# A change to a kernel

A Trainium2 kernel in raw Bass. Each change is traced through the code before it is run; then its result is given, and at the end why.

## The inputs

From the reference program:

~~~python
kernel_name = 'mk_vit_tower_postln_d1_tok_img768_r4_305197'
~~~

The reference program's inputs, by name, type and shape:

~~~text
x: float32 [32, 3, 96, 96]
L0_tok_W_proj: float32 [768, 192]
L0_tok_ln1_g: float32 [768]
L0_tok_ln1_b: float32 [768]
L0_tok_ln2_g: float32 [192]
L0_tok_ln2_b: float32 [192]
L0_attn_W_qkv: float32 [192, 576]
L0_attn_W_proj: float32 [192, 192]
L0_attn_b_proj: float32 [192]
L0_attn_temp: float32 [8, 1, 1]
L0_ffn_slot_params: float32 [192, 8, 4]
L0_ffn_scale: float32 []
L0_ffn_W_down: float32 [8, 192, 24]
L0_ffn_b_down: float32 [8, 24]
L0_ffn_W_up: float32 [8, 24, 192]
L0_ffn_b_up: float32 [8, 192]
~~~

## The kernel

This version passes the check below. Parts that the changes do not touch are left out, as marked.

~~~python
from contextlib import ExitStack
import numpy as np
import concourse.bass as bass
from concourse import mybir
F32 = mybir.dt.float32
ACT = mybir.ActivationFunctionType
ALU = mybir.AluOpType
AX = mybir.AxisListType
B, CH, IMG, PATCH = 32, 3, 96, 16
SIDE = IMG // PATCH
TOK = SIDE * SIDE
NTOK = B * TOK
D = 192
HEADS, DH = 8, D // 8
PD = CH * PATCH * PATCH
KC = PD // 128
GI = 3
NG = (B + GI - 1) // GI
F = D // 2
NE, NP = 8, 4
SL = NE * NP
HID = D // 8
HB = ((0, 5), (5, NG))
NBI = 17
HS = 11
WIDE = {13: (0,), 14: (1, 2), 15: (3,), 16: (4,)}
NEG = -1.0e30
NQN = 2 * GI
NN = NQN + 2 * GI * DH
EPS_TOK, EPS_LN, EPS_L2 = 1e-6, 1e-5, 1e-6
P1 = 9
def at(stage, g, first=0):
    if first <= g < NG:
        stage(g)
def wide(s):
    return WIDE.get(s, ())
def batch(b):
    return HB[b][0] * GI, min(B, HB[b][1] * GI)
def images(g):
    return min(GI, B - g * GI)
def tokens(g):
    return images(g) * TOK
def build(nc, x, x_t, w_tok, ln1_g, ln1_b, ln2_g, ln2_b, g2col, b2col, w_qk, w_v, w_proj, b_proj, temp, slots, scale,
          w_down, b_down, w_up, b_up, ident_h, imgsel_h, negmask_h, out):
    ctx = ExitStack()
    with ctx:
        def sb(name, shape):
            return ctx.enter_context(nc.sbuf_tensor(name, shape, F32))
        def sem(name):
            return ctx.enter_context(nc.semaphore(name))
        ident = sb("ident", [128, 128])
        imgsel = sb("imgsel", [128, GI])
        negmask = sb("negmask", [128, GI * SL])
        g1 = sb("g1", [128, KC])
        b1 = sb("b1", [128, KC])
        wt = sb("wt", [128, KC, D])
        wg = sb("wg", [128, KC, D])
        wc = sb("wc", [128, KC, D])
        bw = sb("bw", [128, D])
        share = sb("share", [128, 128])
        g2 = sb("g2", [F, 2])
        b2 = sb("b2", [F, 2])
        g2row = sb("g2row", [128, D])
        b2row = sb("b2row", [128, D])
        bprow = sb("bprow", [128, D])
        wqk = sb("wqk", [F, 2, 2, HEADS, DH])
        wv = sb("wv", [F, 2, HEADS, 32])
        wp = sb("wp", [128, 2, D])
        tempc = sb("tempc", [128, 2])
        spraw = sb("spraw", [F, 2, NE, NP])
        spsq = sb("spsq", [F, 2, NE, NP])
        spn = sb("spn", [F, 2, NP])
        spe = sb("spe", [F, 2, NP])
        sp3 = sb("sp3", [F, 2, GI, NE, NP])
        scl = sb("scl", [F, 1])
        wd = sb("wd", [F, 2, NE, 32])
        bd = sb("bd", [128, 2])
        wu = sb("wu", [128, 2, D])
        bu = sb("bu", [GI * SL, D])
        mhalf = sb("mhalf", [128, 1])
        phalf = sb("phalf", [128, 8])
        NB = 4
        xs = sb("xs", [128, NB, PD])
        st1 = sb("st1", [128, 2, 2, 6])
        mv1 = sb("mv1", [128, NG, 2])
        var1 = sb("var1", [128, NG])
        rstd1 = sb("rstd1", [128, NG])
        y1 = sb("y1", [128, NB, D])
        xT = sb("xT", [128, KC * NTOK])
        st2 = sb("st2", [128, 2, 6])
        mv2 = sb("mv2", [128, NG, 2])
        var2 = sb("var2", [128, NG])
        rstd2 = sb("rstd2", [128, NG])
        z = sb("z", [128, NG, D])
        hT = sb("hT", [F, 2, NTOK])
        NK = 3
        qp = sb("qp", [128, NK, HEADS, 32])
        km = sb("km", [128, NK, GI, D])
        sq = sb("sq", [128, 2, 2, HEADS, 32])
        lnn = sb("lnn", [128, 2, NN])
        rn = sb("rn", [128, 2, NN])
        rqt = sb("rqt", [128, 2, 2, GI])
        NS = 4
        sc = sb("sc", [128, 2, 2, GI, DH])
        e2 = sb("e2", [128, NS, 2, GI, DH])
        mx = sb("mx", [128, NS, 2, GI])
        pr = sb("pr", [128, NS, 2, GI, 32])
        pc = sb("pc", [128, 2, 2 * GI, 32])
        vT = sb("vT", [128, 2, B, TOK + 1])
        NY = 3
        rden = sb("rden", [128, NY, 2, GI])
        yT = sb("yT", [128, NY, 2, GI, TOK])
        st3 = sb("st3", [128, 2, 6])
        mv3 = sb("mv3", [128, NG, 2])
        pw3 = sb("pw3", [128, NG, 2])
        r3 = sb("r3", [128, NG, 2])
        nrm3 = sb("nrm3", [128, NG])
        inv3 = sb("inv3", [128, NG])
        xn = sb("xn", [128, NG, D])
        NX = 3
        xnT = sb("xnT", [F, NX, 2, GI * TOK])
        lm = sb("lm", [128, NX, GI * SL])
        mC = sb("mC", [128, NX])
        mD = sb("mD", [128, NX])
        eC = sb("eC", [128, NX, GI * SL])
# ... lines 126 to 132 left out
        xt = sb("xt", [F, 2, B, NE, NP])
        hb = sb("hb", [128, 2, NBI * NP])
        uT = sb("uT", [F, NE * 2 * NBI * NP])
        NQ = 6
        yt = sb("yt", [GI * SL, NQ, D])
# ... lines 138 to 144 left out
        ps = ctx.enter_context(nc.psum_tensor("ps", [128, 8, 512], F32))
        def csp():
            return ps[:, 0, 0:D]
        def bwp():
            return ps[:, 1, 0:D]
        def tokp(g):
            return ps[0:tokens(g), 6 + g % 2, 0:D]
        def htp(g):
            return ps[0:F, 5, 0:2 * GI * TOK].rearrange("p (f n) -> p f n", f=2)[:, :, 0:tokens(g)]
        def qkp(g):
            return ps[0:tokens(g), 0, 0:2 * D]
        def vp(g):
            return ps[:, 1, 0:2 * GI * TOK].rearrange("p (m n) -> p m n", m=2)[:, :, 0:tokens(g)]
        def nrmp(g):
            return ps[:, 2, 0:NN]
        def nrmq(g):
            return ps[:, 2, 0:NQN].rearrange("p (m i) -> p m i", m=2)
        def nrmk(g):
            return ps[:, 2, NQN:NN].rearrange("p (m i e) -> p m i e", m=2, i=GI)
        def gramp(g):
            return ps[:, 3, 0:2 * GI * DH].rearrange("p (m i e) -> p m i e", m=2, i=GI)[:, :, 0:images(g), :]
        def yp(g):
            return ps[:, 4, 0:2 * GI * (TOK + 1)].rearrange("p (m i n) -> p m i n", m=2, i=GI)
        def prp(g):
            return ps[0:tokens(g), 4, 0:D]
        def xntp(g):
            return ps[0:F, 5, 0:2 * GI * TOK].rearrange("p (f n) -> p f n", f=2)[:, :, 0:tokens(g)]
        def lgp(g):
            return ps[0:tokens(g), 6, 0:images(g) * SL]
        def ltp(g):
            return ps[0:images(g) * SL, 6, 0:tokens(g)]
        def dp(g):
            return ps[0:tokens(g), 7, 0:images(g) * SL]
        def cp(g):
            return ps[0:images(g) * SL, 7, 128:128 + tokens(g)]
        def xtlp(g):
            return ps[0:F, 7, 0:2 * GI * SL].rearrange("p (f s) -> p f s", f=2)[:, :, 0:images(g) * SL]
        def hp(b, ni):
            return ps[:, 4 * b, 0:2 * ni * NP].rearrange("p (e i) -> p e i", e=2)
        def utp(ni):
            return ps[0:F, 0:4, 0:4 * ni * NP].rearrange("p j (f i e q) -> p j f i e q", f=2, e=2, q=NP)
        def widened(b):
            i0, i1 = batch(b)
            return uT[:, 0:2 * (i1 - i0) * SL].rearrange("p (f i j s) -> p f i j s", f=2, j=4, s=2 * NP)
        def ytp(g):
            return ps[0:images(g) * SL, g % 2, 0:D]
        def yop(g):
            return ps[0:tokens(g), 2 + g % 2, 0:D]
        x_in = [sem(f"x_in{g}") for g in range(NG)]
        xT_in = [sem(f"xT_in{g}") for g in range(NG)]
        ident_in = sem("ident_in")
        ln1_in = sem("ln1_in")
        wtok_in = sem("wtok_in")
        ln2_in = sem("ln2_in")
        wqkv_in = sem("wqkv_in")
        rows_in = sem("rows_in")
        masks_in = sem("masks_in")
        attn_in = sem("attn_in")
        slots_in = sem("slots_in")
        experts_in = sem("experts_in")
        out_done = [sem(f"out_done{i}") for i in range(NQ)]
        cleared = sem("cleared")
        rowsum_ready = sem("rowsum_ready")
        sp_sq = sem("sp_sq")
        sp_sum = sem("sp_sum")
        sp_root = sem("sp_root")
        sp_eps = sem("sp_eps")
        sp_inv = sem("sp_inv")
        sp_scaled = sem("sp_scaled")
        sp_ready = sem("sp_ready")
        share_set = sem("share_set")
        wg_ready = sem("wg_ready")
        csp_ready = sem("csp_ready")
        wc_ready = sem("wc_ready")
        bwp_ready = sem("bwp_ready")
        bw_ready = sem("bw_ready")
        st1_ready = sem("st1_ready")
        mv1_ready = sem("mv1_ready")
        var1_ready = sem("var1_ready")
        rstd1_ready = sem("rstd1_ready")
        y1_ready = sem("y1_ready")
        tokp_ready = sem("tokp_ready")
        st2_ready = sem("st2_ready")
        mv2_ready = sem("mv2_ready")
        var2_ready = sem("var2_ready")
        rstd2_ready = sem("rstd2_ready")
        n_ready = sem("n_ready")
        htp_ready = sem("htp_ready")
        hT_ready = sem("hT_ready")
        rmul_ready = sem("rmul_ready")
        r_ready = sem("r_ready")
        qkp_ready = sem("qkp_ready")
        sq_ready = sem("sq_ready")
        qk_ready = sem("qk_ready")
        nrmp_ready = sem("nrmp_ready")
        lnn_ready = sem("lnn_ready")
        rn_ready = sem("rn_ready")
        rqt_ready = sem("rqt_ready")
        gramp_ready = sem("gramp_ready")
        sc_ready = sem("sc_ready")
        e2_scaled = sem("e2_scaled")
        mx_ready = sem("mx_ready")
        e2_ready = sem("e2_ready")
        pr_ready = sem("pr_ready")
        pc_ready = sem("pc_ready")
        vp_ready = sem("vp_ready")
        v_ready = sem("v_ready")
        yp_ready = sem("yp_ready")
        rden_ready = sem("rden_ready")
        y_ready = sem("y_ready")
        prp_ready = sem("prp_ready")
        z_ready = sem("z_ready")
        st3_ready = sem("st3_ready")
        mv3_ready = sem("mv3_ready")
# ... lines 259 to 264 left out
        xntp_ready = sem("xntp_ready")
        xnT_ready = sem("xnT_ready")
        lgp_ready = sem("lgp_ready")
        lm_ready = sem("lm_ready")
# ... lines 269 to 297 left out
        def _(sp):
            def load_x(g):
                n = tokens(g)
                o = g * GI * TOK * KC
                sp.dma_start(xT[:, o:o + KC * n], x_t[:, o:o + KC * n]).then_inc(xT_in[g], 16)
                if g >= NB:
                    sp.wait_ge(st1_ready, g - NB + 1)
                sp.dma_start(xs[0:n, g % NB, :], x[g * GI * TOK:g * GI * TOK + n, :]).then_inc(x_in[g], 16)
            sp.dma_start(g1[:, :], ln1_g).then_inc(ln1_in, 16)
            sp.dma_start(b1[:, :], ln1_b).then_inc(ln1_in, 16)
            sp.dma_start(wt[:, :, :], w_tok.rearrange("(k p) e -> p k e", p=128)).then_inc(wtok_in, 16)
            load_x(0)
            sp.dma_start(ident[:, :], ident_h).then_inc(ident_in, 16)
            load_x(1)
            load_x(2)
            sp.dma_start(g2[:, :], g2col).then_inc(ln2_in, 16)
            sp.dma_start(b2[:, :], b2col).then_inc(ln2_in, 16)
            sp.dma_start(wqk[:, :, :, :, :].rearrange("p f j h d -> p f (j h d)"), w_qk).then_inc(wqkv_in, 16)
            sp.dma_start(wv[:, :, :, :].rearrange("p f h d -> p f (h d)"), w_v).then_inc(wqkv_in, 16)
            load_x(3)
            sp.dma_start(g2row[:, :], ln2_g.partition_broadcast(128)).then_inc(rows_in, 16)
            sp.dma_start(b2row[:, :], ln2_b.partition_broadcast(128)).then_inc(rows_in, 16)
            sp.dma_start(bprow[:, :], b_proj.partition_broadcast(128)).then_inc(rows_in, 16)
            sp.dma_start(imgsel[:, :], imgsel_h).then_inc(masks_in, 16)
            sp.dma_start(negmask[:, :], negmask_h).then_inc(masks_in, 16)
            sp.dma_start(tempc[:, :], temp).then_inc(attn_in, 16)
            sp.dma_start(wp[:, :, :], w_proj).then_inc(attn_in, 16)
            for g in range(4, NG):
                load_x(g)
            sp.dma_start(spraw[:, :, :, :].rearrange("p f n q -> p f (n q)"),
                         slots.rearrange("(f p) n q -> p f (n q)", f=2)).then_inc(slots_in, 16)
            sp.dma_start(scl[:, :], scale.broadcast_to([F, 1])).then_inc(slots_in, 16)
            sp.dma_start(wd[:, :, :, :].rearrange("p f n h -> p f (n h)"), w_down).then_inc(experts_in, 16)
            sp.dma_start(bd[:, :], b_down).then_inc(experts_in, 16)
            sp.dma_start(bu[:, :], b_up).then_inc(experts_in, 16)
            sp.dma_start(wu[:, :, :].rearrange("p e d -> p (e d)"), w_up).then_inc(experts_in, 16)
            ov = out.rearrange("b n d -> (b n) d")
            for g in range(NG):
                sp.wait_ge(o4_ready, g + 1)
                sp.dma_start(ov[g * GI * TOK:g * GI * TOK + tokens(g), :],
                             o4[0:tokens(g), g % NQ, :]).then_inc(out_done[g % NQ], 16)
            for i in range(NQ):
                sp.wait_ge(out_done[i], 16 * len(range(i, NG, NQ)))
        @block.tensor
        def _(pe):
            def offset():
                pe.wait_ge(ln1_in, 32)
                pe.wait_ge(wtok_in, 16)
                for kc in range(KC):
                    mm = pe.matmul(bwp(), b1[:, kc:kc + 1].broadcast_to([128, 128]), wt[:, kc, :],
                                   start=kc == 0, stop=kc == KC - 1)
                mm.then_inc(bwp_ready, 1)
            def column_means():
                pe.wait_ge(share_set, 1)
                for kc in range(KC):
                    pe.wait_ge(wg_ready, kc + 1)
                    mm = pe.matmul(csp(), share[:, :], wg[:, kc, :], start=kc == 0, stop=kc == KC - 1)
                mm.then_inc(csp_ready, 1)
            def token(g):
                n = tokens(g)
                o = g * GI * TOK * KC
                pe.wait_ge(xT_in[g], 16)
                if g >= 2:
                    pe.wait_ge(y1_ready, g - 1)
                for kc in range(KC):
                    mm = pe.matmul(tokp(g), xT[:, o + kc * n:o + (kc + 1) * n], wc[:, kc, :],
                                   start=kc == 0, stop=kc == KC - 1)
                mm.then_inc(tokp_ready, 1)
# ... lines 366 to 373 left out
            def qk(g):
                t0 = g * GI * TOK
                pe.wait_ge(hT_ready, g + 1)
                if g >= 1:
                    pe.wait_ge(qk_ready, g)
                for f in range(2):
                    mm = pe.matmul(qkp(g), hT[:, f, t0:t0 + tokens(g)],
                                   wqk[:, f, :, :, :].rearrange("p j h d -> p (j h d)"),
                                   start=f == 0, stop=f == 1)
                mm.then_inc(qkp_ready, 1)
            def norms(g):
                n, ni = tokens(g), images(g)
                pe.wait_ge(sq_ready, g + 1)
                if g >= 1:
                    pe.wait_ge(lnn_ready, g)
                for m in range(2):
                    for j in range(4):
                        pe.matmul(nrmq(g)[32 * j:32 * j + 32, m, 0:ni], sq[0:n, g % 2, 0, 4 * m + j, :],
                                  imgsel[0:n, 0:ni], start=True, stop=True, tile_position=(0, 32 * j))
                for i in range(ni):
                    for j in range(4):
                        mm = pe.matmul(nrmk(g)[32 * j:32 * j + 32, :, i, :],
                                       imgsel[0:n, i:i + 1].broadcast_to([n, 32]),
                                       sq[0:n, g % 2, 1, j::4, 0:DH], start=True, stop=True,
                                       tile_position=(0, 32 * j))
                mm.then_inc(nrmp_ready, 1)
            def gram(g):
                pe.wait_ge(qk_ready, g + 1)
                if g >= 1:
                    pe.wait_ge(e2_scaled, g)
                for m in range(2):
                    for j in range(4):
                        h = 4 * m + j
                        mm = pe.matmul(gramp(g)[32 * j:32 * j + 32, m, :, :], qp[0:tokens(g), g % NK, h, :],
                                       km[0:tokens(g), g % NK, 0:images(g), DH * h:DH * h + DH],
                                       start=True, stop=True, tile_position=(0, 32 * j))
                mm.then_inc(gramp_ready, 1)
            def values(g):
                t0 = g * GI * TOK
                if g >= 1:
# ... lines 414 to 419 left out
            def mix(g):
                pe.wait_ge(pc_ready, g + 1)
                pe.wait_ge(v_ready, g + 1)
                if g >= 1:
                    pe.wait_ge(z_ready, g)
                for m in range(2):
                    for i in range(images(g)):
                        for j in range(4):
                            r = slice(32 * j, 32 * j + 32)
                            mm = pe.matmul(yp(g)[r, m, i, :], pc[r, g % 2, GI * m + i, :], vT[r, m, g * GI + i, :],
                                           start=True, stop=True, tile_position=(32 * j, 32 * j))
                mm.then_inc(yp_ready, 1)
            def project(g):
                pe.wait_ge(y_ready, g + 1)
                for m in range(2):
                    mm = pe.matmul(prp(g), yT[:, g % NY, m, 0:images(g), :].rearrange("p i n -> p (i n)"),
                                   wp[:, m, :], start=m == 0, stop=m == 1)
                mm.then_inc(prp_ready, 1)
            def turn_xn(g):
                pe.wait_ge(xn_ready, g + 1)
                if g == 0:
                    pe.wait_ge(hT_ready, NG)
                if g >= 1:
                    pe.wait_ge(xnT_ready, g)
                for f in range(2):
                    mm = pe.transpose(xntp(g)[:, f, :], xn[0:tokens(g), g, f * F:(f + 1) * F],
                                      ident[0:tokens(g), 0:tokens(g)])
                mm.then_inc(xntp_ready, 1)
            def logits(g):
                pe.wait_ge(xnT_ready, g + 1)
                if g == 0:
                    pe.wait_ge(sp_ready, 1)
                    pe.wait_ge(y1_ready, NG)
                if g >= 1:
                    pe.wait_ge(eD_ready, g)
                for f in range(2):
                    mm = pe.matmul(lgp(g), xnT[:, g % NX, f, 0:tokens(g)],
                                   sp3[:, f, 0:images(g), :, :].rearrange("p i n q -> p (i n q)"),
                                   start=f == 0, stop=f == 1)
                mm.then_inc(lgp_ready, 1)
            def turn_l(g):
                pe.wait_ge(lm_ready, g + 1)
                pe.transpose(ltp(g), lm[0:tokens(g), g % NX, 0:images(g) * SL],
                             ident[0:tokens(g), 0:tokens(g)]).then_inc(ltp_ready, 1)
            def turn_dc(g):
                n, s = tokens(g), images(g) * SL
                pe.wait_ge(eD_scaled, g + 1)
                pe.wait_ge(eC_ready, g + 1)
                if g >= 1:
                    pe.wait_ge(xt_ready, g)
                pe.transpose(dp(g), eD[0:s, g % NX, 0:n], ident[0:s, 0:s])
                pe.transpose(cp(g), eC[0:n, g % NX, 0:s], ident[0:n, 0:n]).then_inc(dcp_ready, 1)
            def slot_in(g):
                pe.wait_ge(dm_ready, g + 1)
                pe.wait_ge(cT_ready, g + 1)
                for f in range(2):
                    mm = pe.matmul(xtlp(g)[:, f, :], xn[0:tokens(g), g, f * F:(f + 1) * F],
                                   dm[0:tokens(g), g % NX, 0:images(g) * SL], start=True, stop=True)
                mm.then_inc(xtlp_ready, 1)
            def hidden(b):
                i0, i1 = batch(b)
                pe.wait_ge(xt_ready, HB[b][1])
                if b == 0:
                    pe.wait_ge(qk_ready, NG)
                if b == 1:
                    pe.wait_ge(z_ready, NG)
                for n in range(NE):
                    j = n // 2
                    for f in range(2):
                        mm = pe.matmul(hp(b, i1 - i0)[32 * j:32 * j + 32, n % 2, :], wd[:, f, n, :],
                                       xt[:, f, i0:i1, n, :], start=f == 0, stop=f == 1,
                                       tile_position=(0, 32 * j))
                mm.then_inc(hp_ready, 1)
            def widen(b):
                i0, i1 = batch(b)
                pe.wait_ge(hb_ready, b + 1)
                if b == 0:
                    pe.wait_ge(v_ready, NG)
                    pe.wait_ge(lnn_ready, NG)
                    pe.wait_ge(e2_scaled, NG)
                if b >= 1:
                    pe.wait_ge(yt_ready, HB[b][0])
                    pe.wait_ge(z2_ready, HB[b][0])
                for e in range(2):
                    for f in range(2):
                        for j in range(4):
                            r = slice(32 * j, 32 * j + 32)
                            mm = pe.matmul(utp(i1 - i0)[:, j, f, :, e, :], wu[r, e, f * F:(f + 1) * F],
                                           hb[r, e, 0:(i1 - i0) * NP], start=True, stop=True,
                                           tile_position=(32 * j, 0))
                mm.then_inc(utp_ready, 1)
            def turn_u(g):
                b = sum(g >= e for _, e in HB[:-1])
                i0 = (g - HB[b][0]) * GI
                pe.wait_ge(uT_lower, b + 1)
                pe.wait_ge(uT_upper, b + 1)
                if g >= 2:
                    pe.wait_ge(yt_ready, g - 1)
                for f in range(2):
                    u = widened(b)[:, f, i0:i0 + images(g), :, :]
                    mm = pe.transpose(ytp(g)[:, f * F:(f + 1) * F],
                                      u.rearrange("p i j s -> p (i j s)"), ident[0:F, 0:F])
                mm.then_inc(ytp_ready, 1)
            def combine(g):
                n, sl = tokens(g), images(g) * SL
                pe.wait_ge(cT_ready, g + 1)
                if g >= 2:
                    pe.wait_ge(z2_ready, g - 1)
                pe.matmul(yop(g), cT[0:sl, g, 0:n], bu[0:sl, :], start=True, stop=False)
                pe.wait_ge(yt_ready, g + 1)
                pe.matmul(yop(g), cT[0:sl, g, 0:n], yt[0:sl, g % NQ, :], start=False, stop=True).then_inc(yop_ready, 1)
            offset()
            column_means()
            pe.wait_ge(wc_ready, 1)
            for g in range(P1):
                token(g)
                if g == 2:
                    pe.wait_ge(ident_in, 16)
                if g >= 2:
                    turn_h(g - 2)
            pe.wait_ge(wqkv_in, 32)
            pe.wait_ge(masks_in, 32)
            pe.wait_ge(attn_in, 32)
            pe.wait_ge(bw_ready, 1)
            for s in range(17):
                if s == HS:
                    pe.wait_ge(experts_in, 16 * (3 + 1))
                    hidden(0)
                at(values, s - 2)
                at(project, s - 3)
                at(logits, s - 5)
                at(qk, s)
                at(turn_dc, s - 6)
                at(turn_l, s - 5)
                at(turn_h, s + P1 - 2 - 1, P1 - 2)
                at(token, s + P1 - 1, P1)
                at(gram, s - 1)
                at(mix, s - 2)
                at(turn_xn, s - 4)
                at(slot_in, s - 6)
                at(norms, s)
                if s == HS + 1:
                    widen(0)
                for g in wide(s - 1):
                    combine(g)
                for g in wide(s):
                    turn_u(g)
            combine(4)
            hidden(1)
            widen(1)
            turn_u(5)
            for g in range(6, NG):
                turn_u(g)
                combine(g - 1)
            combine(NG - 1)
        @block.vector
        def _(dve):
            def token_weights():
                dve.wait_ge(ln1_in, 32)
                dve.wait_ge(wtok_in, 16)
                for kc in range(KC):
                    dve.tensor_scalar(wg[:, kc, :], wt[:, kc, :], g1[:, kc:kc + 1], None,
                                      ALU.mult).then_inc(wg_ready, 1)
                dve.wait_ge(wg_ready, KC)
                dve.wait_ge(csp_ready, 1)
                dve.tensor_tensor(wc[:, :, :], wg[:, :, :], csp().unsqueeze(1).broadcast_to([128, KC, D]),
                                  ALU.subtract).then_inc(wc_ready, 1)
                dve.wait_ge(bwp_ready, 1)
                dve.tensor_copy(bw[:, :], bwp()).then_inc(bw_ready, 1)
                dve.wait_ge(bw_ready, 1)
            def x_stats(g):
                n = tokens(g)
                dve.wait_ge(x_in[g], 16)
                if g >= 2:
                    dve.wait_ge(mv1_ready, g - 1)
                for h in range(2):
                    ins = dve.bn_stats(st1[0:n, g % 2, h, :], xs[0:n, g % NB, h * (PD // 2):(h + 1) * (PD // 2)])
                ins.then_inc(st1_ready, 1)
            def x_moments(g):
                n = tokens(g)
                dve.wait_ge(st1_ready, g + 1)
                dve.bn_aggr(mv1[0:n, g, :], st1[0:n, g % 2, :, :].rearrange("p h s -> p (h s)")).then_inc(mv1_ready, 1)
            def token_out(g):
                n = tokens(g)
                dve.wait_ge(tokp_ready, g + 1)
                dve.wait_ge(rstd1_ready, g + 1)
                if g >= NB:
                    dve.wait_ge(n_ready, g - NB + 1)
                dve.scalar_tensor_tensor(y1[0:n, g % NB, :], tokp(g), rstd1[0:n, g:g + 1], bw[0:n, :],
                                         ALU.mult, ALU.add).then_inc(y1_ready, 1)
            def token_stats(g):
                n = tokens(g)
                dve.wait_ge(y1_ready, g + 1)
                if g >= 2:
                    dve.wait_ge(mv2_ready, g - 1)
                dve.bn_stats(st2[0:n, g % 2, :], y1[0:n, g % NB, :]).then_inc(st2_ready, 1)
            def token_moments(g):
                n = tokens(g)
                dve.wait_ge(st2_ready, g + 1)
                dve.bn_aggr(mv2[0:n, g, :], st2[0:n, g % 2, :]).then_inc(mv2_ready, 1)
            def ln2_norm(g):
                n = tokens(g)
                dve.wait_ge(rstd2_ready, g + 1)
                dve.tensor_scalar(z[0:n, g, :], y1[0:n, g % NB, :], mv2[0:n, g, 0:1],
                                  rstd2[0:n, g:g + 1], ALU.subtract, ALU.mult).then_inc(n_ready, 1)
            def slot_sums():
                dve.wait_ge(slots_in, 32)
                dve.tensor_tensor(spsq[:, :, :, :], spraw[:, :, :, :], spraw[:, :, :, :],
                                  ALU.mult).then_inc(sp_sq, 1)
                dve.wait_ge(sp_sq, 1)
                dve.tensor_reduce(spn[:, :, :], spsq[:, :, :, :].rearrange("p f n q -> p f q n"),
                                  AX.X, ALU.add).then_inc(sp_sum, 1)
            def slot_scale():
                dve.wait_ge(sp_root, 1)
                dve.tensor_scalar(spn[:, :, :], spe[:, :, :], EPS_L2, None, ALU.add).then_inc(sp_eps, 1)
                dve.wait_ge(sp_eps, 1)
                dve.reciprocal(spe[:, :, :], spn[:, :, :]).then_inc(sp_inv, 1)
                dve.wait_ge(sp_inv, 1)
                for f in range(2):
                    ins = dve.tensor_tensor(spsq[:, f, :, :], spraw[:, f, :, :],
                                            spe[:, f, :].unsqueeze(1).broadcast_to([F, NE, NP]), ALU.mult)
                ins.then_inc(sp_scaled, 1)
                dve.wait_ge(sp_scaled, 1)
                for i in range(GI):
                    ins = dve.tensor_scalar(sp3[:, :, i, :, :].rearrange("p f n q -> p f (n q)"),
                                            spsq[:, :, :, :].rearrange("p f n q -> p f (n q)"),
                                            scl[:, 0:1], None, ALU.mult)
                ins.then_inc(sp_ready, 1)
# ... lines 648 to 664 left out
            def score_max(g):
                ni = images(g)
                dve.wait_ge(e2_scaled, g + 1)
                dve.tensor_reduce(mx[:, g % NS, :, 0:ni], e2[:, g % NS, :, 0:ni, :], AX.X, ALU.max).then_inc(mx_ready, 1)
# ... lines 669 to 675 left out
            def turn_p(g):
                dve.wait_ge(pr_ready, g + 1)
                if g >= 2:
                    dve.wait_ge(yp_ready, g - 1)
                dve.transpose(pc[:, g % 2, :, :].rearrange("p b d -> p (b d)"),
                              pr[:, g % NS, :, :, :].rearrange("p m i e -> p (m i e)")).then_inc(pc_ready, 1)
            def y_sums(g):
                ni = images(g)
                dve.wait_ge(yp_ready, g + 1)
                if g >= NY:
                    dve.wait_ge(y_ready, g - NY + 1)
                dve.reciprocal(rden[:, g % NY, :, 0:ni], yp(g)[:, :, 0:ni, TOK]).then_inc(rden_ready, 1)
# ... lines 688 to 695 left out
            def residual(g):
                n = tokens(g)
                dve.wait_ge(prp_ready, g + 1)
                dve.wait_ge(r_ready, g + 1)
                dve.tensor_tensor(z[0:n, g, :], prp(g), z[0:n, g, :], ALU.add).then_inc(z_ready, 1)
            def residual_stats(g):
                n = tokens(g)
                dve.wait_ge(z_ready, g + 1)
                if g >= 2:
                    dve.wait_ge(mv3_ready, g - 1)
                dve.bn_stats(st3[0:n, g % 2, :], z[0:n, g, :]).then_inc(st3_ready, 1)
            def residual_moments(g):
                n = tokens(g)
                dve.wait_ge(st3_ready, g + 1)
                dve.bn_aggr(mv3[0:n, g, :], st3[0:n, g % 2, :]).then_inc(mv3_ready, 1)
            def h1_length(g):
                n = tokens(g)
                dve.wait_ge(r3_ready, g + 1)
                dve.tensor_scalar(nrm3[0:n, g:g + 1], r3[0:n, g, 0:1], r3[0:n, g, 1:2], EPS_L2,
                                  ALU.mult, ALU.add).then_inc(nrm3_ready, 1)
            def h1_inverse(g):
                n = tokens(g)
                dve.wait_ge(nrm3_ready, g + 1)
                dve.reciprocal(inv3[0:n, g:g + 1], nrm3[0:n, g:g + 1]).then_inc(inv3_ready, 1)
            def h1(g):
                n = tokens(g)
                dve.wait_ge(r3_ready, g + 1)
                dve.tensor_scalar(z[0:n, g, :], z[0:n, g, :], mv3[0:n, g, 0:1], r3[0:n, g, 0:1],
                                  ALU.subtract, ALU.mult).then_inc(h1_ready, 1)
            def unit_h1(g):
                n = tokens(g)
                dve.wait_ge(h1_ready, g + 1)
                dve.wait_ge(inv3_ready, g + 1)
                dve.tensor_scalar(xn[0:n, g, :], z[0:n, g, :], inv3[0:n, g:g + 1], None,
                                  ALU.mult).then_inc(xn_ready, 1)
# ... lines 731 to 737 left out
            def max_c(g):
                n, s = tokens(g), images(g) * SL
                if g >= NX:
                    dve.wait_ge(eC_ready, g - NX + 1)
                dve.wait_ge(lm_ready, g + 1)
                dve.tensor_reduce(mC[0:n, g % NX:g % NX + 1], lm[0:n, g % NX, 0:s], AX.X, ALU.max,
                                  negate=True).then_inc(mC_ready, 1)
            def max_d(g):
                s = images(g) * SL
# ... lines 747 to 749 left out
                dve.tensor_reduce(mD[0:s, g % NX:g % NX + 1], ltp(g), AX.X, ALU.max,
                                  negate=True).then_inc(mD_ready, 1)
            def invert_sums(g):
                n, s = tokens(g), images(g) * SL
                dve.wait_ge(eD_ready, g + 1)
                dve.wait_ge(eC_ready, g + 1)
                dve.reciprocal(rC[0:n, g:g + 1], sC[0:n, g:g + 1])
                dve.reciprocal(rD[0:s, g:g + 1], sD[0:s, g:g + 1]).then_inc(rD_ready, 1)
            def scale_d(g):
                n, s = tokens(g), images(g) * SL
                dve.wait_ge(rD_ready, g + 1)
                dve.tensor_scalar(eD[0:s, g % NX, 0:n], eD[0:s, g % NX, 0:n], rD[0:s, g:g + 1], None,
                                  ALU.mult).then_inc(eD_scaled, 1)
            def take_d(g):
                n, s = tokens(g), images(g) * SL
                dve.wait_ge(dcp_ready, g + 1)
                if g >= NX:
                    dve.wait_ge(xtlp_ready, g - NX + 1)
                dve.tensor_copy(dm[0:n, g % NX, 0:s], dp(g)).then_inc(dm_ready, 1)
            def take_upper(b):
                i0, i1 = batch(b)
                dve.wait_ge(utp_ready, b + 1)
                if b >= 1:
                    dve.wait_ge(ytp_ready, HB[b][0])
                dve.tensor_copy(widened(b)[:, :, :, 2:4, :].rearrange("p f i j s -> p j (f i) s"),
                                utp(i1 - i0)[:, 2:4, :, :, :, :].rearrange("p j f i e q -> p j (f i) (e q)")).then_inc(uT_upper, 1)
            def last_residual(g):
                n = tokens(g)
                dve.wait_ge(yop_ready, g + 1)
                if g >= NQ:
                    dve.wait_ge(o4_ready, g - NQ + 1)
                dve.scalar_tensor_tensor(z2[0:n, g % NQ, :], yop(g), rC[0:n, g:g + 1], z[0:n, g, :],
                                         ALU.mult, ALU.add).then_inc(z2_ready, 1)
            def last_stats(g):
                n = tokens(g)
                dve.wait_ge(z2_ready, g + 1)
                if g >= 2:
                    dve.wait_ge(mv4_ready, g - 1)
                dve.bn_stats(st4[0:n, g % 2, :], z2[0:n, g % NQ, :]).then_inc(st4_ready, 1)
            def last_moments(g):
                n = tokens(g)
                dve.wait_ge(st4_ready, g + 1)
                dve.bn_aggr(mv4[0:n, g, :], st4[0:n, g % 2, :]).then_inc(mv4_ready, 1)
            def last_shift(g):
                n = tokens(g)
                dve.wait_ge(rstd4_ready, g + 1)
                dve.scalar_tensor_tensor(sh4[0:n, g:g + 1], mv4[0:n, g, 0:1], -1.0, rstd4[0:n, g:g + 1],
                                         ALU.mult, ALU.mult).then_inc(sh4_ready, 1)
            token_weights()
            x_stats(0)
            x_moments(0)
            for s in range(P1):
                at(x_stats, s + 1)
                at(x_moments, s + 1)
                token_out(s)
                token_stats(s)
                at(ln2_norm, s - 1)
                token_moments(s)
            ln2_norm(P1 - 1)
            slot_sums()
            for s in range(HS + 7):
                if s == 4:
                    slot_scale()
                at(x_stats, s + P1 + 1, P1 + 1)
                at(max_c, s - 5)
                at(token_stats, s + P1 - 2, P1)
                at(unit_h1, s - 4)
                at(max_d, s - 5)
                at(token_moments, s + P1 - 2, P1)
                at(scales, s - 1)
                at(x_moments, s + P1 + 1, P1 + 1)
                at(y_sums, s - 2)
                at(scores, s - 1)
                at(token_out, s + P1 - 1, P1)
                at(y_norm, s - 2)
                at(score_max, s - 1)
                at(invert_sums, s - 5)
                at(score_shift, s - 1)
                at(scale_d, s - 5)
                at(h1_length, s - 3)
                at(h1, s - 3)
                at(turn_p, s - 1)
                at(h1_inverse, s - 3)
                at(residual, s - 2)
                at(mask_logits, s - 4)
                at(residual_stats, s - 2)
                at(take_d, s - 5)
                at(ln2_norm, s + P1 - 2, P1)
                at(residual_moments, s - 2)
                if s == HS + 1:
                    take_upper(0)
                for g in wide(s - 1):
                    last_residual(g)
                for g in wide(s - 1):
                    last_stats(g)
                    last_moments(g)
                for g in wide(s - 2):
                    last_shift(g)
            take_upper(1)
            last_shift(4)
            for g in range(5, NG + 1):
                at(last_residual, g, 5)
                at(last_stats, g, 5)
                at(last_moments, g, 5)
                at(last_shift, g - 1, 5)
        @block.scalar
        def _(act):
            def take_h(g):
                t0 = g * GI * TOK
                act.wait_ge(htp_ready, g + 1)
                for f in range(2):
                    ins = act.activation(hT[:, f, t0:t0 + tokens(g)], htp(g)[:, f, :], ACT.Identity,
                                         bias=b2[:, f:f + 1], scale=g2[:, f:f + 1])
                ins.then_inc(hT_ready, 1)
            def square(g):
                n = tokens(g)
                act.wait_ge(qkp_ready, g + 1)
                if g >= 2:
                    act.wait_ge(nrmp_ready, g - 1)
                p = qkp(g).rearrange("p (j h d) -> p (j h) d", j=2, h=HEADS)
                act.activation(sq[0:n, g % 2, :, :, 0:DH].rearrange("p j h d -> p (j h) d"), p,
                               ACT.Square).then_inc(sq_ready, 1)
            def take_qk(g):
                n, ni = tokens(g), images(g)
                act.wait_ge(qkp_ready, g + 1)
                if g >= NK:
                    act.wait_ge(gramp_ready, g - NK + 1)
                p = qkp(g).rearrange("p (j h d) -> p (j h) d", j=2, h=HEADS)
                for i in range(ni):
                    act.activation(km[0:n, g % NK, i, :], qkp(g)[:, D:2 * D], ACT.Copy,
                                   scale=imgsel[0:n, i:i + 1])
                act.activation(qp[0:n, g % NK, :, 0:DH], p[:, 0:HEADS, :], ACT.Copy).then_inc(qk_ready, 1)
            def take_v(g):
                i0, ni = g * GI, images(g)
                act.wait_ge(vp_ready, g + 1)
                act.activation(vT[:, :, i0:i0 + ni, 0:TOK], vp(g).rearrange("p m (i n) -> p m i n", i=ni),
                               ACT.Copy).then_inc(v_ready, 1)
            def exp_e(g):
                ni = images(g)
                act.wait_ge(e2_ready, g + 1)
                if g >= NS:
                    act.wait_ge(pc_ready, g - NS + 1)
                act.activation(pr[:, g % NS, :, 0:ni, 0:DH], e2[:, g % NS, :, 0:ni, :], ACT.Exp).then_inc(pr_ready, 1)
            def norm_logs(g):
                act.wait_ge(nrmp_ready, g + 1)
                if g >= 2:
                    act.wait_ge(rn_ready, g - 1)
                act.activation(lnn[:, g % 2, :], nrmp(g), ACT.Ln).then_inc(lnn_ready, 1)
            def norm_roots(g):
                act.wait_ge(lnn_ready, g + 1)
                if g >= 2:
                    act.wait_ge(sc_ready, g - 1)
                act.activation(rn[:, g % 2, :], lnn[:, g % 2, :], ACT.Exp, scale=-0.5).then_inc(rn_ready, 1)
            def take_xn(g):
                act.wait_ge(xntp_ready, g + 1)
                if g >= NX:
                    act.wait_ge(lgp_ready, g - NX + 1)
                act.activation(xnT[:, g % NX, :, 0:tokens(g)], xntp(g), ACT.Copy).then_inc(xnT_ready, 1)
            def exp_c(g):
                n, s = tokens(g), images(g) * SL
# ... lines 910 to 914 left out
            def exp_d(g):
                n, s = tokens(g), images(g) * SL
                act.wait_ge(mD_ready, g + 1)
                act.activation(eD[0:s, g % NX, 0:n], ltp(g), ACT.Exp,
                               bias=mD[0:s, g % NX:g % NX + 1], accum_out=sD[0:s, g:g + 1]).then_inc(eD_ready, 1)
            def take_c(g):
                n, s = tokens(g), images(g) * SL
                act.wait_ge(dcp_ready, g + 1)
                act.wait_ge(dm_ready, g + 1)
                act.activation(cT[0:s, g, 0:n], cp(g), ACT.Copy).then_inc(cT_ready, 1)
            def take_slots(g):
                i0, ni = g * GI, images(g)
                act.wait_ge(xtlp_ready, g + 1)
                act.activation(xt[:, :, i0:i0 + ni, :, :].rearrange("p f i n q -> p f (i n q)"),
                               xtlp(g), ACT.Copy).then_inc(xt_ready, 1)
            def gelu(b):
                i0, i1 = batch(b)
                act.wait_ge(hp_ready, b + 1)
                if b >= 1:
                    act.wait_ge(utp_ready, b)
                for e in range(2):
                    ins = act.activation(hb[:, e, 0:(i1 - i0) * NP], hp(b, i1 - i0)[:, e, :],
                                         ACT.Gelu, bias=bd[:, e:e + 1])
                ins.then_inc(hb_ready, 1)
            def take_y(g):
                s = images(g) * SL
                act.wait_ge(ytp_ready, g + 1)
                if g >= NQ:
                    act.wait_ge(yop_ready, g - NQ + 1)
                act.activation(yt[0:s, g % NQ, :], ytp(g), ACT.Copy).then_inc(yt_ready, 1)
            def take_lower(b):
                i0, i1 = batch(b)
                act.wait_ge(utp_ready, b + 1)
                if b >= 1:
                    act.wait_ge(ytp_ready, HB[b][0])
                act.activation(widened(b)[:, :, :, 0:2, :].rearrange("p f i j s -> p j (f i) s"),
                               utp(i1 - i0)[:, 0:2, :, :, :, :].rearrange("p j f i e q -> p j (f i) (e q)"),
                               ACT.Copy).then_inc(uT_lower, 1)
            def last_norm(g):
                n = tokens(g)
                act.wait_ge(sh4_ready, g + 1)
                if g >= NQ:
                    act.wait_ge(out_done[g % NQ], 16 * (g // NQ))
                act.activation(o4[0:n, g % NQ, :], z2[0:n, g % NQ, :], ACT.Identity,
                               bias=sh4[0:n, g:g + 1], scale=rstd4[0:n, g:g + 1]).then_inc(o4_ready, 1)
            act.preload_act_table_set("natural_log_exp_and_others")
            act.wait_ge(ln2_in, 32)
            for g in range(P1 - 2):
                take_h(g)
            act.wait_ge(masks_in, 32)
            act.wait_ge(cleared, 4)
            for s in range(17):
                at(exp_e, s - 2)
                at(take_v, s - 2)
                at(square, s)
                at(take_c, s - 6)
                if s == HS:
                    act.wait_ge(experts_in, 16 * (3 + 1))
                    gelu(0)
                at(take_h, s + P1 - 2 - 1, P1 - 2)
                at(take_qk, s)
                at(norm_logs, s)
                at(exp_c, s - 5)
                at(norm_roots, s)
                at(exp_d, s - 5)
                at(take_xn, s - 4)
                at(take_slots, s - 6)
                if s == HS + 1:
                    take_lower(0)
                for g in wide(s):
                    take_y(g)
                for g in wide(s - 3):
                    last_norm(g)
            last_norm(1)
            last_norm(2)
            gelu(1)
            take_lower(1)
            take_y(5)
            take_y(6)
            last_norm(3)
            take_y(7)
            last_norm(4)
            take_y(8)
            last_norm(5)
            take_y(9)
            last_norm(6)
            take_y(10)
            for g in range(7, NG):
                last_norm(g)
        @block.gpsimd
        def _(pool):
            pool.memset(share[:, :], 1.0 / PD).then_inc(share_set, 1)
            pool.memset(mhalf[:, :], -0.5).then_inc(cleared, 1)
            pool.memset(phalf[:, :], 0.5)
            pool.memset(sq[:, :, :, :, :], 1.0)
            pool.memset(qp[:, :, :, :], 0.0).then_inc(cleared, 1)
            pool.memset(pr[:, :, :, :, :], 0.0).then_inc(cleared, 1)
            pool.memset(vT[:, :, :, TOK:TOK + 1], 1.0).then_inc(cleared, 1)
            pool.wait_ge(cleared, 4)
            def ln1_var(g):
                n = tokens(g)
                pool.wait_ge(mv1_ready, g + 1)
                pool.tensor_scalar(var1[0:n, g:g + 1], mv1[0:n, g, 1:2], EPS_TOK, None,
                                   ALU.add).then_inc(var1_ready, 1)
            def ln1_root(g):
                n = tokens(g)
                pool.wait_ge(var1_ready, g + 1)
                pool.tensor_tensor(rstd1[0:n, g:g + 1], var1[0:n, g:g + 1], mhalf[0:n, 0:1],
                                   ALU.pow).then_inc(rstd1_ready, 1)
            def ln2_var(g):
                n = tokens(g)
                pool.wait_ge(mv2_ready, g + 1)
                pool.tensor_scalar(var2[0:n, g:g + 1], mv2[0:n, g, 1:2], EPS_TOK, None,
                                   ALU.add).then_inc(var2_ready, 1)
            def ln2_root(g):
                n = tokens(g)
                pool.wait_ge(var2_ready, g + 1)
                pool.tensor_tensor(rstd2[0:n, g:g + 1], var2[0:n, g:g + 1], mhalf[0:n, 0:1],
                                   ALU.pow).then_inc(rstd2_ready, 1)
            def keep_h_gain(g):
                n = tokens(g)
                pool.wait_ge(n_ready, g + 1)
                pool.wait_ge(htp_ready, g + 1)
                pool.tensor_tensor(z[0:n, g, :], z[0:n, g, :], g2row[0:n, :], ALU.mult).then_inc(rmul_ready, 1)
            def keep_h_offset(g):
                n = tokens(g)
                pool.wait_ge(rmul_ready, g + 1)
                pool.tensor_tensor(z[0:n, g, :], z[0:n, g, :], b2row[0:n, :], ALU.add).then_inc(r_ready, 1)
            def q_scale(g):
                pool.wait_ge(rn_ready, g + 1)
                if g >= 2:
                    pool.wait_ge(sc_ready, g - 1)
                pool.tensor_tensor(rqt[:, g % 2, :, :], rn[:, g % 2, 0:NQN].rearrange("p (m i) -> p m i", m=2),
                                   tempc[:, :].unsqueeze(2).broadcast_to([128, 2, GI]),
                                   ALU.mult).then_inc(rqt_ready, 1)
            def ln3_var(g):
                n = tokens(g)
# ... lines 1052 to 1096 left out
def constants():
    token = np.arange(128) // TOK
    imgsel = (token[:, None] == np.arange(GI)[None, :]).astype(np.float32)
    slot = np.arange(GI * SL) // SL
    negmask = np.where(token[:, None] == slot[None, :], 0.0, NEG).astype(np.float32)
    return {"ident": np.eye(128, dtype=np.float32), "imgsel": imgsel, "negmask": negmask}
def kernel(**inputs):
# ... lines 1104 to 1136 left out
    arrays["in_b_up"] = np.tile(np.repeat(w["ffn_b_up"], NP, axis=0), (GI, 1))
# ... lines 1138 to 1140 left out
    for name, a in arrays.items():
        args.append(nc.dram_tensor(name, a.shape, mybir.dt.from_np(a.dtype), kind="ExternalInput").ap())
    out = nc.dram_tensor("out_0", (B, TOK, D), F32, kind="ExternalOutput").ap()
# ... lines 1144 to 1147 left out
~~~

## The check

Each version is built for the chip and then run in the instruction-level simulator with its race detector on. The run must end, and the outputs must be finite and agree with the reference within bounds. A version can fail by a data race, a semaphore race, a deadlock, NaN or inf, wrong values, a read of memory that it has not written, or a refusal by the build. The simulator fills memory that was never written with NaN and refuses most reads of bytes that still belong to an earlier tile.

## Change 1, to the kernel above

~~~diff
--- before.py
+++ after.py
@@ -20,10 +20,10 @@
 NE, NP = 8, 4
 SL = NE * NP
 HID = D // 8
-HB = ((0, 5), (5, NG))
-NBI = 17
-HS = 11
-WIDE = {13: (0,), 14: (1, 2), 15: (3,), 16: (4,)}
+HB = ((0, 6), (6, NG))
+NBI = 18
+HS = 12
+WIDE = {13: (0,), 14: (1, 2), 15: (3,), 16: (4, 5)}
 NEG = -1.0e30
 NQN = 2 * GI
 NN = NQN + 2 * GI * DH
@@ -78,6 +78,7 @@
         wu = sb("wu", [128, 2, D])
         bu = sb("bu", [GI * SL, D])
         mhalf = sb("mhalf", [128, 1])
+        steady = sb("steady", [128, 128])
         phalf = sb("phalf", [128, 8])
         NB = 4
         xs = sb("xs", [128, NB, PD])
@@ -206,6 +207,7 @@
         cleared = sem("cleared")
         rowsum_ready = sem("rowsum_ready")
         sp_sq = sem("sp_sq")
+        steady_set = sem("steady_set")
         sp_sum = sem("sp_sum")
         sp_root = sem("sp_root")
         sp_eps = sem("sp_eps")
@@ -476,6 +478,9 @@
                     mm = pe.matmul(xtlp(g)[:, f, :], xn[0:tokens(g), g, f * F:(f + 1) * F],
                                    dm[0:tokens(g), g % NX, 0:images(g) * SL], start=True, stop=True)
                 mm.then_inc(xtlp_ready, 1)
+            def keep_busy(count, bank):
+                for _ in range(count):
+                    pe.matmul(ps[:, bank, 0:128], steady[:, :], steady[:, :], start=True, stop=True)
             def hidden(b):
                 i0, i1 = batch(b)
                 pe.wait_ge(xt_ready, HB[b][1])
@@ -528,8 +533,11 @@
                 pe.matmul(yop(g), cT[0:sl, g, 0:n], bu[0:sl, :], start=True, stop=False)
                 pe.wait_ge(yt_ready, g + 1)
                 pe.matmul(yop(g), cT[0:sl, g, 0:n], yt[0:sl, g % NQ, :], start=False, stop=True).then_inc(yop_ready, 1)
+            pe.wait_ge(steady_set, 1)
+            keep_busy(11, 3)
             offset()
             column_means()
+            keep_busy(3, 3)
             pe.wait_ge(wc_ready, 1)
             for g in range(P1):
                 token(g)
@@ -542,12 +550,12 @@
             pe.wait_ge(attn_in, 32)
             pe.wait_ge(bw_ready, 1)
             for s in range(17):
+                at(values, s - 2)
+                at(project, s - 3)
+                at(logits, s - 5)
                 if s == HS:
                     pe.wait_ge(experts_in, 16 * (3 + 1))
                     hidden(0)
-                at(values, s - 2)
-                at(project, s - 3)
-                at(logits, s - 5)
                 at(qk, s)
                 at(turn_dc, s - 6)
                 at(turn_l, s - 5)
@@ -555,10 +563,10 @@
                 at(token, s + P1 - 1, P1)
                 at(gram, s - 1)
                 at(mix, s - 2)
-                at(turn_xn, s - 4)
-                at(slot_in, s - 6)
-                at(norms, s)
-                if s == HS + 1:
+                if s == NG:
+                    pe.wait_ge(qk_ready, NG)
+                    keep_busy(2, 0)
+                if s == HS:
                     widen(0)
                 for g in wide(s - 1):
                     combine(g)
@@ -566,9 +574,12 @@
                     turn_u(g)
             combine(4)
             hidden(1)
+            combine(5)
+            keep_busy(6, 5)
             widen(1)
-            turn_u(5)
-            for g in range(6, NG):
+            keep_busy(3, 5)
+            turn_u(6)
+            for g in range(7, NG):
                 turn_u(g)
                 combine(g - 1)
             combine(NG - 1)
@@ -807,7 +818,7 @@
                 token_moments(s)
             ln2_norm(P1 - 1)
             slot_sums()
-            for s in range(HS + 7):
+            for s in range(HS + 6):
                 if s == 4:
                     slot_scale()
                 at(x_stats, s + P1 + 1, P1 + 1)
@@ -836,7 +847,7 @@
                 at(take_d, s - 5)
                 at(ln2_norm, s + P1 - 2, P1)
                 at(residual_moments, s - 2)
-                if s == HS + 1:
+                if s == HS:
                     take_upper(0)
                 for g in wide(s - 1):
                     last_residual(g)
@@ -847,11 +858,12 @@
                     last_shift(g)
             take_upper(1)
             last_shift(4)
-            for g in range(5, NG + 1):
-                at(last_residual, g, 5)
-                at(last_stats, g, 5)
-                at(last_moments, g, 5)
-                at(last_shift, g - 1, 5)
+            last_shift(5)
+            for g in range(6, NG + 1):
+                at(last_residual, g, 6)
+                at(last_stats, g, 6)
+                at(last_moments, g, 6)
+                at(last_shift, g - 1, 6)
         @block.scalar
         def _(act):
             def take_h(g):
@@ -966,11 +978,11 @@
             for s in range(17):
                 at(exp_e, s - 2)
                 at(take_v, s - 2)
-                at(square, s)
-                at(take_c, s - 6)
                 if s == HS:
                     act.wait_ge(experts_in, 16 * (3 + 1))
                     gelu(0)
+                at(square, s)
+                at(take_c, s - 6)
                 at(take_h, s + P1 - 2 - 1, P1 - 2)
                 at(take_qk, s)
                 at(norm_logs, s)
@@ -979,7 +991,7 @@
                 at(exp_d, s - 5)
                 at(take_xn, s - 4)
                 at(take_slots, s - 6)
-                if s == HS + 1:
+                if s == HS:
                     take_lower(0)
                 for g in wide(s):
                     take_y(g)
@@ -989,21 +1001,21 @@
             last_norm(2)
             gelu(1)
             take_lower(1)
-            take_y(5)
             take_y(6)
+            take_y(7)
             last_norm(3)
-            take_y(7)
+            take_y(8)
             last_norm(4)
-            take_y(8)
+            take_y(9)
             last_norm(5)
-            take_y(9)
+            take_y(10)
             last_norm(6)
-            take_y(10)
             for g in range(7, NG):
                 last_norm(g)
         @block.gpsimd
         def _(pool):
             pool.memset(share[:, :], 1.0 / PD).then_inc(share_set, 1)
+            pool.memset(steady[:, :], 1.0).then_inc(steady_set, 1)
             pool.memset(mhalf[:, :], -0.5).then_inc(cleared, 1)
             pool.memset(phalf[:, :], 0.5)
             pool.memset(sq[:, :, :, :, :], 1.0)
~~~

### Trace

1. Hunks in the diff's order.
 - Constants: `HB = ((0, 6), (6, NG))`, `NBI = 18`, `HS = 12`, and `WIDE` 16 becomes `(4, 5)`. This resizes `hb` and `uT`, and the shapes of `hp`, `utp` and `widened`.
 - New SBUF tensor `steady` [128, 128] fp32.
 - New semaphore `steady_set`.
 - New helper `keep_busy(count, bank)`: matmuls of `steady` into `ps[:, bank, 0:128]`.
 - PE prologue: `pe.wait_ge(steady_set, 1)`, `keep_busy(11, 3)`, then `keep_busy(3, 3)` after `column_means()`.
 - PE loop, top: `values`, `project`, `logits` move ahead of `hidden(0)`.
 - PE loop, middle: four lines go, namely `at(turn_xn, s - 4)`, `at(slot_in, s - 6)`, `at(norms, s)` and `if s == HS + 1:`. Four come, namely `if s == NG:` with a wait on `qk_ready` and `keep_busy(2, 0)`, and `if s == HS:`.
 - PE tail: `combine(5)`, `keep_busy(6, 5)`, `keep_busy(3, 5)`, `turn_u(6)`, range from 7.
 - DVE: loop to `HS + 6`, `take_upper(0)` at `s == HS`, tail from 6 with `last_shift(5)`.
 - ACT: `gelu(0)` before `square`, `take_lower(0)` at `s == HS`, and the `take_y` tail shifted by one.
 - Pool: `memset(steady)` with `steady_set`.

2. Batch constants. NG = 34 // 3 = 11. `batch(0)` = (0, 18) and `batch(1)` = (18, 32), so ni is 18 and 14. `uT` holds 8*2*18*4 = 1152 elements, and `widened(0)` takes 2*18*32 = 1152. It fits exactly. `hb` holds 18*4 = 72 per e, and `hidden(0)` makes 72 columns. `utp(18)` takes 4*18*4 = 288 columns of each bank and `hp(0, 18)` takes 144, both under 512. The shapes close.

3. `steady`: 512 bytes per partition, with `uT` and `hb` growing by 256 and 32 bytes. The growth is small, and the total cannot be formed because some allocations are left out. The bytes are written by `pool.memset(steady[:, :], 1.0).then_inc(steady_set, 1)`. Can PE read them earlier? `pe.wait_ge(steady_set, 1)` stands before the first `keep_busy`, and the increment is attached to the memset itself, which the Trainium skill's GPSIMD page says completes when the writes have landed. All 128 partitions and 128 columns are covered. The operands are fp32 in SBUF and the output is 128 fp32 columns of one PSUM bank, which is legal for PE.

4. Prologue banks. `keep_busy(11, 3)` and `keep_busy(3, 3)` write bank 3. `bwp()` is bank 1, `csp()` is bank 0, and `tokp` uses 6 and 7. No other engine touches bank 3 until `gram(0)` has written it and incremented `gramp_ready`. The PSUM page of the Trainium skill states that MATMULs start and complete in program order, so `gram(0)`, with `start=True`, lands after the fillers. Nothing collides here.

5. The PE loop's middle hunk. Do the three removed calls reappear elsewhere? The loop after the change, for each s, reads: `values`, `project`, `logits`, the `hidden(0)` branch, `qk`, `turn_dc`, `turn_l`, `turn_h`, `token`, `gram`, `mix`, the `s == NG` branch, the `s == HS` widen, `combine`, `turn_u`. The hunk header `-555,10 +563,10` agrees: three context lines, four out, four in, three context. The preceding hunk re-adds only `values`, `project` and `logits`. The tail adds none of the three. So `norms`, `turn_xn` and `slot_in` are still defined but never called.

6. What waits on them? `norms` carries the only printed `mm.then_inc(nrmp_ready, 1)`. On ACT, `norm_logs(g)` starts with `act.wait_ge(nrmp_ready, g + 1)`, and `square(g)` for g >= 2 waits on `nrmp_ready` too. `at(norm_logs, s)` is still in the ACT loop. Could a left-out body supply the increment? The hidden PE bodies are `turn_h`, left out whole, and `values`, left out in part, belonging to `htp_ready` and `vp_ready`. A norm increment there would be one that the passing version also made in addition to `norms`, and the printed lines show `norms` as its producer.

7. Running s = 0. PE: `qk(0)` waits `hT_ready >= 1`, met by `take_h(0)`, writes bank 0 and raises `qkp_ready` to 1. ACT: `square(0)` passes on `qkp_ready >= 1`; `take_qk(0)` passes and raises `qk_ready` to 1; `norm_logs(0)` waits `nrmp_ready >= 1` with the value at 0. In the old loop `norms(0)` would follow `sq_ready` = 1 and raise it. Now nothing does, and ACT stops.

8. PE onward. At s = 1, `qk(1)` waits `qk_ready >= 1`, met, and `gram(0)` runs after `qk_ready >= 1`. At s = 2, `values(0)` comes first, with its body partly left out, then `qk(2)` needs `qk_ready >= 2`. That needs `take_qk(1)`, which sits behind the blocked `norm_logs(0)` on ACT. PE stops no later than there. DVE's score chain needs `rn` from `norm_roots(0)`, also behind the blocked instruction. SP then waits at `sp.wait_ge(o4_ready, 1)` for ever, because `last_norm` is never reached. No remaining instruction can raise `nrmp_ready`, whatever the timing.

9. The other two removed calls would each stop the kernel as well. `take_xn(0)` waits `xntp_ready >= 1`, which only `turn_xn` raises. `take_slots(0)` waits `xtlp_ready >= 1`, raised only by `slot_in`, and `hidden(0)` waits `xt_ready >= 6`, raised only by `take_slots`. These stand later in the order than the stop in step 7.

10. Remaining places, briefly.
 - `keep_busy(2, 0)` at s = 11: could it overwrite bank 0 while ACT reads it? `pe.wait_ge(qk_ready, NG)` covers `take_qk(10)`, and `square(10)` precedes that on ACT's strict FIFO. This closes.
 - `hidden(0)` at s = 12 writes bank 0 after these fillers, in PE order.
 - `widen(0)` at s = 12 waits `hb_ready >= 1`, and `gelu(0)` now sits at s = 12 before `take_lower(0)`, so that order is consistent.
 - `combine(5)` waits `yt_ready >= 6`. `take_y(5)` is in `wide(16)`, inside ACT's loop, and `turn_u(5)` is in PE's s = 16. DVE's loop ends at s = 17, which handles `last_residual(5)` through `wide(16)`, and `last_shift(5)` follows it.
 - `keep_busy(6, 5)` on bank 5: its last reader would be `take_xn(10)`. `combine(5)` and `hidden(1)` come before it, and `hidden(1)` waits `xt_ready >= 11`, which `take_slots(10)` raises after `take_xn(10)` on ACT. This closes too, though it is never reached.

11. Does anything fail before the stop? The accesses ahead of it are the prologue fillers and stages whose printed waits are unchanged. Steps 3 and 4 closed the fillers, and no new unwritten read or illegal operand was found. The fault met first is the missing producer of `nrmp_ready` at `norm_logs(0)`, and it is certain on every schedule. The forecast is a deadlock.

Verdict before the run: it deadlocks (chance of passing: 2 in 100).

### Result

The version deadlocked.

~~~text
DeadlockException: Deadlock detected!
simulate(): machine quiescent with 27 timeline(s) still parked — deadlock:
  core 0 I-103: parked on SemWait { wait: SyncWait { sync_type: semaphore, id: 228, ant_name: Some("o4_ready"), wait_mode: sem_ge_imm, wait_value: Some(1), wait_reg: None }, receive_overhead_ns: 0 }
  core 0 I-1323: parked on SemWait { wait: SyncWait { sync_type: semaphore, id: 175, ant_name: Some("rqt_ready"), wait_mode: sem_ge_imm, wait_value: Some(1), wait_reg: None }, receive_overhead_ns: 7 }
  core 0 I-2082: parked on SemWait { wait: SyncWait { sync_type: semaphore, id: 172, ant_name: Some("nrmp_ready"), wait_mode: sem_ge_imm, wait_value: Some(1), wait_reg: None }, receive_overhead_ns: 8 }
[cut]
~~~

## Trying a fix

Steps 5 to 7 found it: `nrmp_ready` parked at 1 is `norm_logs(0)`, whose producer `norms` is never called. `o4_ready` at 1 is SP's first output wait; `rqt_ready` at 1 is likely the score chain. The list is cut. Step 9's `turn_xn` and `slot_in` also need their calls back.

~~~diff
--- before.py
+++ after.py
@@ -564,4 +564,7 @@
                 at(gram, s - 1)
                 at(mix, s - 2)
+                at(turn_xn, s - 4)
+                at(slot_in, s - 6)
+                at(norms, s)
                 if s == NG:
                     pe.wait_ge(qk_ready, NG)
~~~

All three producers return in their old order, before the fillers and `widen(0)`. At s = 12, `hidden(0)` needs `xt_ready` 6 from stage 11, and ACT reaches `take_lower(0)` because `turn_xn(8)` and `slot_in(6)` precede `widen(0)`. The tail orders of `combine(5)`, `widen(1)` and `last_shift(5)` also close. The remaining risk is code first reached now: the regrouped batches against the left-out Pool tail, and the SBUF total, which the build already accepted. Chance of passing: 91 in 100.

The patched version passed the check.

The pass confirms that restoring the three calls cures the fault: each wait gets its producer back. The pass also covers the regrouped batches, the fillers and the tail as one program, which was not run on a chip. It does not prove any of these hunks alone. The patch adds no order beyond that of the passing kernel and gives up no part of the change. The forecast's doubt about Pool's tail concerned left-out lines. No other printed place needs mending.

## Why change 1 failed

A wait whose only producer is never issued cannot be met; the rule comes from the code and the message. Before the change, the PE loop called `turn_xn`, `slot_in` and `norms` in every trip whose group was in range, which supplied ACT's waits on `xntp_ready`, `xtlp_ready` and `nrmp_ready`. A chip would hang too, as the hang page of the Trainium skill lists unsatisfiable semaphore waits as a cause (not run).

The trace in hindsight. Step 5 decided the case by matching the hunk's four removed and four added lines and finding the three calls nowhere else. Steps 7 to 9 hold as well: the message shows the wait of step 7, and the patched version restores the producers that steps 7 and 9 name. Steps 6 and 8 touched left-out bodies (`turn_h`, `values`, the score chain), but the stop on ACT rests on printed lines. The closures in steps 2, 3 and 10 on batch shapes, `steady` and bank reuse could be tested only in part by the failing run, which stopped early. The patched version keeps all those lines and passes the simulator.

To carry over. When a hunk moves or replaces calls in a software-pipelined engine loop, look for each removed call elsewhere in that engine's stream, and compare the increments that remain on each semaphore it raised with the counts that the waits still issued on any engine ask for.
